# A change to a kernel

A Trainium2 kernel in raw Bass. Each change is traced through the code before it is run; then its result is given, and at the end why.

## The inputs

From the reference program:

~~~python
kernel_name = 'mk_adj_preln_d1_adj_256_281715'
_drawn_inputs = setup_inputs
def setup_inputs(seed: int = 0):
    np.random.seed(seed)
    _w = jnp.asarray
    def _rec_inputs():
        import jax
        import jax.numpy as jnp
        _gk = jax.random.key(seed)
        x = -0.0005207 + 1.001 * jax.random.normal(jax.random.fold_in(_gk, 1), (8192, 256), jnp.float32)
        _a = jax.random.bernoulli(jax.random.fold_in(_gk, 2), 0.00195312, (8192, 8192))
        _a = jnp.logical_or(_a, jnp.eye(8192, dtype=bool))
        _af = _a.astype(jnp.float32)
        adj = _af
        return x, adj
    x, adj = _rec_inputs()
    def _L0_gnn_setup():
        import jax, jax.numpy as jnp
        import numpy as np
        N = 8192
        F = 256
        NEG_INF = -9000000000000000.0
        ALPHA = 0.2
        THRESH = 1e-06
        key = jax.random.key(seed)
        k1, k2, k3, k4 = jax.random.split(key, 4)
        x = jax.random.normal(k1, (N, F), jnp.float32)
        h0 = jax.random.normal(k2, (N, F), jnp.float32)
        limit = float(np.sqrt(6.0 / (2 * F + 1)) * 1.414)
        a = jax.random.uniform(k3, (2 * F, 1), jnp.float32, -limit, limit)
        temp = jnp.zeros((5,), jnp.float32)
        adj = jax.random.bernoulli(k4, 0.005, (N, N)).astype(jnp.float32)
        adj = jnp.maximum(adj, jnp.eye(N, dtype=jnp.float32))
        return {'x': x, 'h0': h0, 'a': a, 'temp': temp, 'adj': adj, 'l': 1}
    _L0_gnn_all = _L0_gnn_setup()
    _L0_gnn_in = {k: v for k, v in _L0_gnn_all.items() if k in ('h0', 'a', 'temp', )}
    del _L0_gnn_all
    return {
        "x": x,
        "adj": adj,
        "L0_gnn_h0": _L0_gnn_in["h0"],
        "L0_gnn_a": _L0_gnn_in["a"],
        "L0_gnn_temp": _L0_gnn_in["temp"],
    }
def setup_inputs(seed=0):
    import zlib
    import numpy as np
    out = dict(_drawn_inputs(seed))
    spreads = {'L0_gnn_temp': (0.0, 0.8)}
    factors = {}
    for name, (base, spread) in spreads.items():
        noise = np.random.default_rng([zlib.crc32(name.encode()), seed]).standard_normal(out[name].shape)
        drawn = base * np.exp(spread * noise) if base else spread * noise
        out[name] = jnp.asarray(drawn.astype(out[name].dtype))
    for name, factor in factors.items():
        out[name] = (out[name] * factor).astype(out[name].dtype)
    return out
~~~

## The kernel

This version passes the check below.

~~~python
import concourse.bass as bass
from concourse import mybir
from contextlib import ExitStack
def graph_attention_layer(nc, x, adj, h0, a, temp, out):
    F32, F16, BF16 = mybir.dt.float32, mybir.dt.float16, mybir.dt.bfloat16
    ALU = mybir.AluOpType
    ACT = mybir.ActivationFunctionType
    AX = mybir.AxisListType
    P = 128
    N, F = x.shape
    TILES = N // P
    GROUP = 1024
    GPT = N // GROUP
    QPG = GROUP // P
    BODY = 3
    STEPS = BODY * GPT
    TURNS = TILES // BODY
    END = TILES * GPT - (TURNS - 1) * STEPS
    V_SLOTS = 12
    GROUPS = TILES * GPT
    CHUNK = 2 * GROUP
    CPT = N // CHUNK
    ADJ_SLOTS = 4
    PAIR_SLOTS = 4
    XG = 8
    NXG = TILES // XG
    BLK = 4
    NBLK = TILES // BLK
    ALPHA, EPS, THRESH = 0.2, 1e-5, 1e-6
    H_SCALE = 2.0 ** 11
    U_SCALE = 2.0 ** 15
    FEAT_SCALE = 2.0 ** 10
    HI_LAG = 2
    SPLIT_LAG = GPT + 3
    STORE_LAG = SPLIT_LAG + 4
    BY_SCALAR = (3,)
    E1_AT = 5
    E2_AT = 6
    MM_LAG = 3
    hs_dram = nc.dram_tensor("hs_scratch", (TILES, P, F), F32, kind="Internal").ap()
    ut_dram = nc.dram_tensor("ut_scratch", (TILES * GPT, P, 2 * GROUP), F16, kind="Internal").ap()
    fh_dram = nc.dram_tensor("feat_pair_scratch", (TILES, P, 2 * F), F16, kind="Internal").ap()
    ft_dram = nc.dram_tensor("feat_scratch", (TILES, P, F + 1), F32, kind="Internal").ap()
    x_t = x.rearrange("(t p) f -> t p f", p=P)
    h0_t = h0.rearrange("(t p) f -> t p f", p=P)
    out_t = out.rearrange("(t p) f -> t p f", p=P)
    adj_t = adj.rearrange("(t p) (g c) -> t g p c", p=P, c=GROUP)
    ctx = ExitStack()
    with ctx:
        def sb(name, shape, dt=F32):
            return ctx.enter_context(nc.sbuf_tensor(name, shape, dt))
        def pb(name, shape):
            return ctx.enter_context(nc.psum_tensor(name, shape, F32))
        def sem(name):
            return ctx.enter_context(nc.semaphore(name))
        rows = sb("rows", [P, 2, N])
        row_b, row_q = rows[:, 0, :], rows[:, 1, :]
        work = sb("work", [P, V_SLOTS + ADJ_SLOTS, GROUP])
        adj_sb = work[:, V_SLOTS:V_SLOTS + ADJ_SLOTS, :]
        xpair = sb("xpair", [P, TILES, 2 * F], F16)
        pair = sb("pair", [P, PAIR_SLOTS, 2, GROUP], F16)
        junk = sb("junk", [P, CHUNK], BF16)
        pu = sb("pu", [P, F])
        hrow = sb("hrow", [P, F + 1])
        fpair = sb("fpair", [P, 2 * F], F16)
        ident = sb("ident", [P, P])
        neg_ident = sb("neg_ident", [P, P], F16)
        c_all = sb("c_all", [P, TILES])
        vs = sb("vs", [P, BODY, GPT])
        sq_part = sb("sq_part", [P, BODY, CPT])
        small = sb("small", [P, 40])
        vsum, wden = small[:, 0:1], small[:, 1:2]
        rnorm = [small[:, 32 + i:33 + i] for i in range(BODY)]
        rbias = [small[:, 35 + i:36 + i] for i in range(BODY)]
        two_sq, s_row = small[:, 6:8], small[:, 8:9]
        gmax, ngmax, ngmax_q, gmax_c = (small[:, 9 + i:10 + i] for i in range(4))
        sig = small[:, 13:18]
        c1, nc3, m2s, k0, k_a, k_i = (small[:, 18 + i:19 + i] for i in range(6))
        om1, om0 = small[:, 24:25], small[:, 25:26]
        sq_sum = small[:, 26:27]
        acol = small[:, 28:32]
        acc = [pb(f"acc{i}", [P, 2 * F]) for i in range(BODY)]
        ps_t = [pb(f"ps_t{i}", [P, GROUP]) for i in range(2)]
        ps_f1 = pb("ps_f1", [P, TILES])
        xs = work[:, :, :].rearrange("p a (t f) -> p (a t) f", f=F)
        stats = row_b[:, 0:TILES * 6].rearrange("p (t s) -> p t s", s=6)
        mv = row_b[:, TILES * 6:TILES * 8].rearrange("p (t s) -> p t s", s=2)
        ve, rstd, ytmp, hsc, nbias = (row_b[:, TILES * (8 + i):TILES * (9 + i)] for i in range(5))
        gblk = pu[:, 0:NBLK]
        h_t = [pair[:, i, :, :].rearrange("p a c -> p (a c)").bitcast(F32) for i in range(2)]
        a2_wide = hrow[:, 0:F].rearrange("p (k m) -> p k m", m=P)
        fx = rows[:, :, :].rearrange("p a n -> p (a n)").bitcast(F16).rearrange("p (t f) -> p t f", f=2 * F)
        ut_sb = work[:, :, :].rearrange("p a n -> p (a n)").bitcast(F16).rearrange("p (s c) -> p s c", c=4 * GROUP)
        ep = pair[:, :, :, :].rearrange("p s a c -> p (s a c)").bitcast(F32)[:, 0:8 * (F + 4)].rearrange(
            "p (s k f) -> p s k f", s=2, f=F + 4)
        names = """res_done pool_waited scratch_out id_done acol_in temp_in stats_done aggr_done ve_done sd_done rstd_chain nb_done relu_done
            split_done ht_ps ht_sb f2_ps f1_done f2_sb blk_max gm_chain row_done c_done a2_done
            sig_e coef_chain t_done v_done den_chain r_done norm_done sq_done tr_done hi_done lo_v lo_s
            mm_done e1_done pu_done pool_chain feat_done hs_in mm2_done e3_done
            out_done out_chain""".split()
        S = {n: sem(n) for n in names}
        x_in = [sem(f"x_in{i}") for i in range(NXG)]
        adj_in = [sem(f"adj_in{i}") for i in range(ADJ_SLOTS)]
        ut_out = [sem(f"ut_out{i}") for i in range(PAIR_SLOTS)]
        PAIRS = TILES // 2
        UT_SLOTS = 8
        QPT = GPT // 2
        ut_in = [sem(f"ut_in{i}") for i in range(UT_SLOTS)]
        fx_in = [sem(f"fx_in{i}") for i in range(NXG)]
        ep_in = [sem(f"ep_in{i}") for i in range(2)]
        o_out = [sem(f"o_out{i}") for i in range(2)]
        HS_STORED = 16 * NXG
        def wait_lo(eng, u, m):
            t, g = BODY * u + m // GPT, m % GPT
            by_s = [i for i in range(g + 1) if i in BY_SCALAR]
            if g in BY_SCALAR:
                eng.wait_ge(S["lo_s"], len(BY_SCALAR) * t + len(by_s))
            else:
                eng.wait_ge(S["lo_v"], (GPT - len(BY_SCALAR)) * t + g + 1 - len(by_s))
        HS_STORED = 16 * NXG
        POOL_OPS = 10
        def turns(eng, step, lag):
            for k in range(STEPS):
                step(0, k, True)
            with eng.Fori(1, TURNS) as u:
                for k in range(STEPS):
                    step(u, k, False)
            for k in range(STEPS, END + lag):
                step(TURNS - 1, k, False)
        def exists(m, first):
            return (m >= 0 or not first) and m < END
        block = ctx.enter_context(nc.Block())
        @block.sync
        def _(sp):
            for g in range(NXG):
                sp.dma_start(xs[:, g * XG:(g + 1) * XG, :],
                             x_t[g * XG:(g + 1) * XG].rearrange("t p f -> p t f")).then_inc(x_in[g], 16)
            for g in range(NXG):
                sp.wait_ge(S["relu_done"], XG * (g + 1))
                sp.dma_start(hs_dram[g * XG:(g + 1) * XG].rearrange("t p f -> p t f"),
                             xs[:, g * XG:(g + 1) * XG, :]).then_inc(S["scratch_out"], 16)
            sp.wait_ge(S["scratch_out"], HS_STORED)
            sp.wait_ge(S["split_done"], 2 * NBLK)
            sp.wait_ge(S["ht_ps"], NBLK)
            for g in range(ADJ_SLOTS):
                sp.dma_start(adj_sb[:, g, :], adj_t[0, g]).then_inc(adj_in[g], 16)
            def step(u, k, first):
                if k < END and not (first and k < ADJ_SLOTS):
                    sp.wait_ge(S["v_done"], STEPS * u + k - ADJ_SLOTS + 1)
                    sp.dma_start(adj_sb[:, k % ADJ_SLOTS, :], adj_t[BODY * u + k // GPT, k % GPT])\
                        .then_inc(adj_in[k % ADJ_SLOTS], 16)
                m = k - STORE_LAG
                if exists(m, first):
                    wait_lo(sp, u, m)
                    sp.dma_start(ut_dram[STEPS * u + m], pair[:, m % PAIR_SLOTS].rearrange("p a c -> p (a c)"))\
                        .then_inc(ut_out[m % PAIR_SLOTS], 16)
                m = k - 2 * GPT
                if exists(m, first) and k % GPT == 3:
                    t = BODY * u + m // GPT
                    sp.wait_ge(S["scratch_out"], HS_STORED + 32 * t)
                    sp.dma_start(hrow[:, 0:F], hs_dram[t]).then_inc(S["hs_in"], 16)
            turns(sp, step, 2 * GPT)
            def load_fx(g):
                if g == 0:
                    sp.wait_ge(S["t_done"], GROUPS // 2)
                sp.wait_ge(S["scratch_out"], HS_STORED + 32 * XG * (g + 1))
                sp.dma_start(fx[:, g * XG:(g + 1) * XG, :],
                             fh_dram[g * XG:(g + 1) * XG].rearrange("t p f -> p t f")).then_inc(fx_in[g], 16)
            def load_ut(v, q, first):
                if not first:
                    sp.wait_ge(S["mm2_done"], UT_SLOTS * v + q - UT_SLOTS + 1)
                sp.dma_start(ut_sb[:, q, :].rearrange("p (g c) -> p g c", g=2),
                             ut_dram[bass.ds(2 * GPT * v + 2 * q, 2)].rearrange("g p c -> p g c"))\
                    .then_inc(ut_in[q], 16)
            def load_ep(v, par, first):
                t = 2 * v + par
                if not first:
                    sp.wait_ge(S["out_done"], t - 1)
                for i, src in enumerate((x_t[t], h0_t[t])):
                    sp.dma_start(ep[:, par, i, 0:F], src).then_inc(ep_in[par], 16)
                sp.dma_start(ep[:, par, 2, 0:F + 1], ft_dram[t]).then_inc(ep_in[par], 16)
            def store_out(v, par):
                sp.wait_ge(S["out_done"], 2 * v + par + 1)
                sp.dma_start(out_t[2 * v + par], ep[:, par, 3, 0:F]).then_inc(o_out[par], 16)
            sp.wait_ge(S["tr_done"], GROUPS)
            sp.wait_ge(S["sq_done"], GROUPS // 2)
            for i in range(PAIR_SLOTS):
                sp.wait_ge(ut_out[i], 16 * GROUPS // PAIR_SLOTS)
            for q in range(QPT):
                load_fx(2 * q)
                if q < QPT - 1:
                    load_fx(2 * q + 1)
                load_ut(0, q, True)
            load_fx(NXG - 1)
            sp.wait_ge(S["mm_done"], GROUPS)
            load_ep(0, 0, True)
            for q in range(QPT, 2 * QPT):
                load_ut(0, q, True)
            load_ep(0, 1, True)
            with sp.Fori(1, PAIRS) as v:
                for par in range(2):
                    for q in range(QPT):
                        load_ut(v, par * QPT + q, False)
                    load_ep(v, par, False)
                    store_out(v - 1, par)
            for par in range(2):
                store_out(PAIRS - 1, par)
            for par in range(2):
                sp.wait_ge(o_out[par], 16 * PAIRS)
        @block.gpsimd
        def _(pool):
            pool.memset(ident[:, :], 0.0).then_inc(S["id_done"], 1)
            pool.wait_ge(S["id_done"], 1)
            pool.affine_select(out=ident[:, :], in_=ident[:, :], compare_op=ALU.not_equal, fill=1.0, base=0,
                               pattern=[[-1, P]], channel_multiplier=1).then_inc(S["id_done"], 1)
            pool.wait_ge(S["id_done"], 2)
            pool.tensor_scalar(neg_ident[:, :], ident[:, :], -1.0, None, ALU.mult).then_inc(S["id_done"], 1)
            pool.wait_ge(S["coef_chain"], 7)
            def wait(semaphore, value):
                pool.wait_ge(semaphore, value)
                pool.sem_inc(S["pool_waited"], 1)
            def epilogue(t, par, first):
                def then(op, i):
                    op.then_inc(S["pool_chain"], 1)
                    wait(S["pool_chain"], POOL_OPS * t + i)
                wait(S["sq_done"], CPT * (t + 1))
                then(pool.tensor_tensor(two_sq, sq_part[:, par, 0:2], sq_part[:, par, 2:4], ALU.add), 1)
                then(pool.tensor_tensor(sq_sum, two_sq[:, 0:1], two_sq[:, 1:2], ALU.add), 2)
                wait(S["hs_in"], 16 * (t + 1))
                then(pool.tensor_scalar(hrow[:, F:F + 1], sq_sum, 0.5, None, ALU.mult), 3)
                then(pool.tensor_scalar(s_row, hrow[:, F:F + 1], -1.0 / H_SCALE, m2s, ALU.mult, ALU.add), 4)
                then(pool.tensor_scalar(hrow[:, 0:F], hrow[:, 0:F], s_row, None, ALU.mult), 5)
                wait(S["pu_done"], t + 1)
                then(pool.tensor_tensor(hrow[:, 0:F], hrow[:, 0:F], pu[:, :], ALU.add), 6)
                then(pool.tensor_scalar(pu[:, :], hrow[:, 0:F], THRESH, -THRESH, ALU.min, ALU.max), 7)
                then(pool.tensor_tensor(hrow[:, 0:F], hrow[:, 0:F], pu[:, :], ALU.subtract), 8)
                then(pool.tensor_scalar(pu[:, :], hrow[:, 0:F], FEAT_SCALE, None, ALU.mult), 9)
                if not first:
                    wait(S["scratch_out"], HS_STORED + 32 * t)
                then(pool.tensor_copy(fpair[:, 0:F], pu[:, :]), 10)
                pool.tensor_tensor(fpair[:, F:2 * F], pu[:, :], fpair[:, 0:F], ALU.subtract)\
                    .then_inc(S["feat_done"], 1)
            for t in range(BODY):
                epilogue(t, t, t == 0)
            with pool.Fori(1, TURNS) as u:
                for par in range(BODY):
                    epilogue(BODY * u + par, par, False)
            epilogue(TILES - 1, (TILES - 1) % BODY, False)
        @block.scalar
        def _(act):
            act.dma_start(acol, a.rearrange("(w p) o -> p (w o)", p=P), allow_slow_non_contiguous=True)\
                .then_inc(S["acol_in"], 16)
            act.dma_start(sig, temp.partition_broadcast(P)).then_inc(S["temp_in"], 16)
            act.wait_ge(S["ve_done"], 1)
            act.activation(rstd, ve, ACT.Sqrt).then_inc(S["sd_done"], 1)
            act.wait_ge(S["nb_done"], 1)
            def f2_out(b):
                act.wait_ge(S["f2_ps"], b + 1)
                act.activation(row_q[:, b * BLK * P:(b + 1) * BLK * P], acc[b % 2][:, :], ACT.Copy,
                               scale=1.0 / H_SCALE).then_inc(S["f2_sb"], 1)
            for t in range(TILES):
                act.activation(xs[:, t, :], xs[:, t, :], ACT.Relu, bias=nbias[:, t:t + 1],
                               scale=hsc[:, t:t + 1]).then_inc(S["relu_done"], 1)
                if t % BLK == BLK - 1 and t >= 3 * BLK:
                    f2_out(t // BLK - 3)
            for b in range(NBLK - 3, NBLK):
                f2_out(b)
            act.wait_ge(S["gm_chain"], 4)
            act.wait_ge(S["f2_sb"], NBLK)
            for c in range(CPT):
                cs = slice(c * CHUNK, (c + 1) * CHUNK)
                act.activation(row_b[:, cs], row_q[:, cs], ACT.Exp, bias=ngmax).then_inc(S["row_done"], 1)
                act.wait_ge(S["row_done"], 2 * c + 1)
                act.activation(row_q[:, cs], row_q[:, cs], ACT.Exp, bias=ngmax_q, scale=ALPHA)\
                    .then_inc(S["row_done"], 1)
                if c == 0:
                    act.wait_ge(S["f1_done"], NBLK)
                    act.activation(c_all[:, :], ps_f1[:, :], ACT.Exp, bias=gmax_c,
                                   scale=(1.0 - ALPHA) / H_SCALE).then_inc(S["c_done"], 1)
            act.wait_ge(S["temp_in"], 16)
            act.activation(sig, sig, ACT.Exp, scale=-1.0).then_inc(S["sig_e"], 1)
            def high(u, k, first):
                act.wait_ge(S["tr_done"], STEPS * u + k + 1)
                if not (first and k < PAIR_SLOTS):
                    act.wait_ge(S["mm_done"], STEPS * u + k - PAIR_SLOTS + 1)
                    act.wait_ge(ut_out[k % PAIR_SLOTS],
                                16 * (STEPS // PAIR_SLOTS * u + k // PAIR_SLOTS))
                act.activation(pair[:, k % PAIR_SLOTS, 0, :], ps_t[k % 2][:, :], ACT.Copy).then_inc(S["hi_done"], 1)
            def step(u, k, first):
                par, ck = (k // GPT) % BODY, (k % GPT) // 2
                s0 = k // 2 * 2 % V_SLOTS
                chunk = work[:, s0:s0 + 2, :].rearrange("p a c -> p (a c)")
                t, c = BODY * u + k // GPT, STEPS // 2 * u + k // 2
                if k < END and k % 2 == 0:
                    if k % GPT == 0:
                        act.wait_ge(S["r_done"], t + 1)
                    act.activation(chunk, chunk, ACT.Identity, bias=rbias[par], scale=rnorm[par])\
                        .then_inc(S["norm_done"], 1)
                if k < END and k % 2 == 1:
                    act.wait_ge(S["norm_done"], c + 1)
                    if k % GPT == 1 and not (first and k < BODY * GPT):
                        act.wait_ge(S["pool_chain"], POOL_OPS * (t - BODY) + 1)
                    if not (first and k == 1):
                        act.wait_ge(S["sq_done"], c)
                    act.activation(junk[:, :], chunk, ACT.Square, scale=1.0 / U_SCALE,
                                   accum_out=sq_part[:, par, ck:ck + 1]).then_inc(S["sq_done"], 1)
                m = k - HI_LAG - 1
                if exists(m, first) and m % GPT in BY_SCALAR:
                    act.wait_ge(S["res_done"], len(BY_SCALAR) * (BODY * u + m // GPT) + BY_SCALAR.index(m % GPT) + 1)
                    act.activation(pair[:, m % PAIR_SLOTS, 1, :], ps_t[m % 2][:, :], ACT.Copy).then_inc(S["lo_s"], 1)
                m = k - HI_LAG
                if exists(m, first):
                    high(u, m, first)
                m = k - 2 * GPT
                if exists(m, first) and k % GPT == 0:
                    t = BODY * u + m // GPT
                    act.wait_ge(S["feat_done"], t + 1)
                    act.dma_start(fh_dram[t], fpair[:, :]).then_inc(S["scratch_out"], 16)
                    act.dma_start(ft_dram[t], hrow[:, :]).then_inc(S["scratch_out"], 16)
                m = k - GPT
                if exists(m, first) and k % GPT == E1_AT:
                    t = BODY * u + m // GPT
                    act.wait_ge(S["mm_done"], GPT * (t + 1))
                    if not (first and t == 0):
                        act.wait_ge(S["feat_done"], t)
                    act.activation(pu[:, :], acc[m // GPT % BODY][:, F:2 * F], ACT.Copy,
                                   scale=1.0 / (U_SCALE * H_SCALE)).then_inc(S["e1_done"], 1)
            turns(act, step, GPT + 1)
            def phase2(v, par):
                t = 2 * v + par
                act.wait_ge(S["mm2_done"], QPT * (t + 1))
                if not (isinstance(t, int) and t == 0):
                    act.wait_ge(S["out_done"], t)
                act.activation(pu[:, :], acc[par][:, F:2 * F], ACT.Copy,
                               scale=1.0 / (U_SCALE * FEAT_SCALE)).then_inc(S["e3_done"], 1)
            act.wait_ge(S["feat_done"], TILES)
            phase2(0, 0)
            phase2(0, 1)
            with act.Fori(1, PAIRS) as v:
                phase2(v, 0)
                phase2(v, 1)
        @block.vector
        def _(dve):
            dve.wait_ge(S["acol_in"], 16)
            for k in range(2):
                dve.tensor_copy(a2_wide[:, k, :], acol[:, 2 + k:3 + k].to_broadcast([P, P]))\
                    .then_inc(S["a2_done"], 1)
            for g in range(NXG):
                dve.wait_ge(x_in[g], 16)
                for t in range(g * XG, (g + 1) * XG):
                    dve.bn_stats(stats[:, t, :], xs[:, t, :]).then_inc(S["stats_done"], 1)
            dve.wait_ge(S["stats_done"], TILES)
            for t in range(TILES):
                dve.bn_aggr(mv[:, t, :], stats[:, t, :]).then_inc(S["aggr_done"], 1)
            dve.wait_ge(S["aggr_done"], TILES)
            dve.tensor_scalar(ve, mv[:, :, 1], EPS, None, ALU.add).then_inc(S["ve_done"], 1)
            dve.wait_ge(S["sd_done"], 1)
            done = [0]
            def then(name, op):
                done[0] += 1
                op.then_inc(S[name], 1)
                dve.wait_ge(S[name], done[0])
            then("rstd_chain", dve.reciprocal(rstd, rstd))
            then("rstd_chain", dve.tensor_tensor(ytmp, rstd, rstd, ALU.mult))
            then("rstd_chain", dve.tensor_tensor(ytmp, ytmp, ve, ALU.mult))
            then("rstd_chain", dve.tensor_scalar(ytmp, ytmp, -0.5 * H_SCALE, 1.5 * H_SCALE, ALU.mult, ALU.add))
            then("rstd_chain", dve.tensor_tensor(hsc, rstd, ytmp, ALU.mult))
            dve.scalar_tensor_tensor(nbias, mv[:, :, 0], -1.0, hsc, ALU.mult, ALU.mult).then_inc(S["nb_done"], 1)
            def split_h(b):
                ts = slice(b * BLK, (b + 1) * BLK)
                dve.wait_ge(S["relu_done"], BLK * (b + 1))
                dve.tensor_copy(xpair[:, ts, 0:F], xs[:, ts, :]).then_inc(S["split_done"], 1)
                dve.wait_ge(S["split_done"], 2 * b + 1)
                dve.tensor_tensor(xpair[:, ts, F:2 * F], xs[:, ts, :], xpair[:, ts, 0:F], ALU.subtract)\
                    .then_inc(S["split_done"], 1)
            for b in range(NBLK):
                dve.wait_ge(S["ht_ps"], b + 1)
                if b >= 2:
                    dve.wait_ge(S["f1_done"], b - 1)
                dve.tensor_copy(h_t[b % 2], ps_t[b % 2][:, :]).then_inc(S["ht_sb"], 1)
                split_h(b)
                if b >= 2:
                    dve.wait_ge(S["f2_sb"], b - 1)
                    dve.reduce_max(gblk[:, b - 2:b - 1], row_q[:, (b - 2) * BLK * P:(b - 1) * BLK * P], AX.X)\
                        .then_inc(S["blk_max"], 1)
            for b in range(NBLK - 2, NBLK):
                dve.wait_ge(S["f2_sb"], b + 1)
                dve.reduce_max(gblk[:, b:b + 1], row_q[:, b * BLK * P:(b + 1) * BLK * P], AX.X)\
                    .then_inc(S["blk_max"], 1)
            dve.wait_ge(S["blk_max"], NBLK)
            done[0] = 0
            then("gm_chain", dve.reduce_max(gmax, gblk, AX.X))
            then("gm_chain", dve.tensor_scalar(ngmax, gmax, -1.0, None, ALU.mult))
            then("gm_chain", dve.tensor_scalar(ngmax_q, gmax, -ALPHA, None, ALU.mult))
            then("gm_chain", dve.tensor_scalar(gmax_c, gmax, 1.0 - ALPHA, None, ALU.mult))
            dve.wait_ge(S["sig_e"], 1)
            done[0] = 0
            then("coef_chain", dve.tensor_scalar(sig, sig, 1.0, None, ALU.add))
            then("coef_chain", dve.reciprocal(sig, sig))
            then("coef_chain", dve.tensor_scalar(m2s, sig[:, 2:3], -1.0 / H_SCALE, 1.0 / H_SCALE, ALU.mult, ALU.add))
            then("coef_chain", dve.tensor_scalar(nc3, sig[:, 3:4], -1.0, None, ALU.mult))
            then("coef_chain", dve.tensor_copy(c1, sig[:, 1:2]))
            then("coef_chain", dve.tensor_scalar(om1, sig[:, 1:2], -1.0, 1.0, ALU.mult, ALU.add))
            then("coef_chain", dve.tensor_scalar(om0, sig[:, 0:1], -1.0, 1.0, ALU.mult, ALU.add))
            then("coef_chain", dve.tensor_tensor(k0, om1, om0, ALU.mult))
            then("coef_chain", dve.tensor_tensor(k_a, om1, sig[:, 0:1], ALU.mult))
            dve.wait_ge(S["c_done"], 1)
            dve.wait_ge(S["scratch_out"], 16 * NXG)
            def step(u, k, first):
                par, g = (k // GPT) % BODY, k % GPT
                t = BODY * u + k // GPT
                slot = k % V_SLOTS
                if k < END and k % 2 == 0:
                    cs = slice(g * GROUP, g * GROUP + CHUNK)
                    if first and k < GPT:
                        dve.wait_ge(S["row_done"], g + 2)
                    if not (first and k < V_SLOTS):
                        dve.wait_ge(S["tr_done"], STEPS * u + k - V_SLOTS + 2)
                        dve.wait_ge(S["sq_done"], STEPS // 2 * u + (k - V_SLOTS) // 2 + 1)
                    dve.scalar_tensor_tensor(work[:, slot:slot + 2, :].rearrange("p a c -> p (a c)"), row_b[:, cs],
                                             c_all[:, bass.ds(t, 1)], row_q[:, cs], ALU.mult, ALU.max)\
                        .then_inc(S["t_done"], 1)
                    dve.wait_ge(S["t_done"], STEPS // 2 * u + k // 2 + 1)
                if k < END:
                    dve.wait_ge(adj_in[k % ADJ_SLOTS], 16 * (STEPS // ADJ_SLOTS * u + k // ADJ_SLOTS + 1))
                    dve.scalar_tensor_tensor(work[:, slot, :], adj_sb[:, k % ADJ_SLOTS, :], 0.0, work[:, slot, :],
                                             ALU.is_gt, ALU.mult, accum_out=vs[:, par, g:g + 1])\
                        .then_inc(S["v_done"], 1)
                if k < END and g == GPT - 1:
                    chain = S["den_chain"]
                    dve.wait_ge(S["v_done"], STEPS * u + k + 1)
                    dve.reduce_sum(vsum, vs[:, par, :], AX.X).then_inc(chain, 1)
                    dve.wait_ge(chain, 3 * t + 1)
                    dve.tensor_scalar(rbias[par], vsum, 0.0, U_SCALE / N, ALU.is_equal, ALU.mult).then_inc(chain, 1)
                    dve.wait_ge(chain, 3 * t + 2)
                    dve.scalar_tensor_tensor(wden, vsum, 1.0 / U_SCALE, rbias[par], ALU.mult, ALU.add)\
                        .then_inc(chain, 1)
                    dve.wait_ge(chain, 3 * t + 3)
                    dve.reciprocal(rnorm[par], wden).then_inc(S["r_done"], 1)
                m = k - SPLIT_LAG
                if exists(m, first) and m % GPT not in BY_SCALAR:
                    dve.wait_ge(S["hi_done"], STEPS * u + m + 1)
                    dve.tensor_tensor(pair[:, m % PAIR_SLOTS, 1, :], ps_t[m % 2][:, :], pair[:, m % PAIR_SLOTS, 0, :],
                                      ALU.subtract).then_inc(S["lo_v"], 1)
                m = k - 2 * GPT
                if exists(m, first) and g == E2_AT:
                    finish_pu(BODY * u + m // GPT, m // GPT % BODY, U_SCALE * H_SCALE, "e1_done", "pu_done")
            def finish_pu(t, par, scale, ready, done_name):
                dve.wait_ge(S[ready], t + 1)
                dve.scalar_tensor_tensor(pu[:, :], acc[par][:, 0:F], 1.0 / scale, pu[:, :], ALU.mult, ALU.add)\
                    .then_inc(S[done_name], 1)
            turns(dve, step, 2 * GPT)
            def phase2(v, par, first):
                t = 2 * v + par
                xt, h0t, ft, o = (ep[:, par, i, 0:F] for i in range(4))
                rowsum = ep[:, par, 2, F:F + 1]
                chain = S["out_chain"]
                def then(op, i):
                    op.then_inc(chain, 1)
                    dve.wait_ge(chain, 5 * t + i)
                dve.wait_ge(ep_in[par], 48 * (v + 1))
                then(dve.scalar_tensor_tensor(k_i, rowsum, c1, k_a, ALU.mult, ALU.add), 1)
                dve.wait_ge(S["e3_done"], t + 1)
                then(dve.scalar_tensor_tensor(pu[:, :], acc[par][:, 0:F], 1.0 / (U_SCALE * FEAT_SCALE), pu[:, :],
                                              ALU.mult, ALU.add), 2)
                if not first:
                    dve.wait_ge(o_out[par], 16 * v)
                then(dve.scalar_tensor_tensor(ft, pu[:, :], nc3, ft, ALU.mult, ALU.add), 3)
                then(dve.scalar_tensor_tensor(o, pu[:, :], c1, xt, ALU.mult, ALU.add), 4)
                then(dve.scalar_tensor_tensor(o, ft, k_i, o, ALU.mult, ALU.add), 5)
                dve.scalar_tensor_tensor(o, h0t, k0, o, ALU.mult, ALU.add).then_inc(S["out_done"], 1)
            phase2(0, 0, True)
            phase2(0, 1, True)
            with dve.Fori(1, PAIRS) as v:
                phase2(v, 0, False)
                phase2(v, 1, False)
        @block.tensor
        def _(pe):
            pe.wait_ge(S["id_done"], 2)
            pe.wait_ge(S["a2_done"], 2)
            pe.wait_ge(S["id_done"], 3)
            def f2_block(b):
                pe.wait_ge(S["ht_sb"], b + 1)
                if b >= 2:
                    pe.wait_ge(S["f2_sb"], b - 1)
                for k in range(2):
                    last = pe.matmul(acc[b % 2][:, :], a2_wide[:, k, :], h_t[b % 2][:, k * BLK * P:(k + 1) * BLK * P],
                                     start=(k == 0), stop=(k == 1))
                last.then_inc(S["f2_ps"], 1)
                for i in range(BLK):
                    for k in range(2):
                        c0 = (k * BLK + i) * P
                        last = pe.matmul(ps_f1[:, b * BLK + i:b * BLK + i + 1], h_t[b % 2][:, c0:c0 + P],
                                         acol[:, k:k + 1], start=(k == 0), stop=(k == 1))
                last.then_inc(S["f1_done"], 1)
            for b in range(NBLK):
                pe.wait_ge(S["relu_done"], BLK * (b + 1))
                if b >= 2:
                    pe.wait_ge(S["ht_sb"], b - 1)
                for k in range(2):
                    for i in range(BLK):
                        c0 = (k * BLK + i) * P
                        last = pe.transpose(ps_t[b % 2][:, c0:c0 + P], xs[:, b * BLK + i, k * P:(k + 1) * P], ident[:, :])
                last.then_inc(S["ht_ps"], 1)
                if b >= 1:
                    f2_block(b - 1)
            f2_block(NBLK - 1)
            pe.wait_ge(S["c_done"], 1)
            pe.wait_ge(S["split_done"], 2 * NBLK)
            def products(bank, high, low, feats, start, stop):
                whole = lambda stop: pe.matmul(bank[:, :], high, feats, start=start, stop=stop)
                half = lambda: pe.matmul(bank[:, 0:F], low, feats[:, 0:F], start=False, stop=False)
                if stop:
                    half()
                    return whole(True)
                whole(False)
                return half()
            def step(u, k, first):
                if k < END:
                    if k % 2 == 0:
                        pe.wait_ge(S["norm_done"], STEPS // 2 * u + k // 2 + 1)
                    if not (first and k < 2):
                        wait_lo(pe, u, k - 2)
                    for q in range(QPG):
                        last = pe.matmul(ps_t[k % 2][:, q * P:(q + 1) * P], work[:, k % V_SLOTS, q * P:(q + 1) * P],
                                         ident[:, :], is_transpose=True, start=(q % 4 == 0), stop=(q % 4 == 3))
                    last.then_inc(S["tr_done"], 1)
                m = k - 1
                if exists(m, first) and m % GPT in BY_SCALAR:
                    pe.wait_ge(S["hi_done"], STEPS * u + m + 1)
                    for q in range(2):
                        qs = slice(q * 4 * P, (q + 1) * 4 * P)
                        last = pe.matmul(ps_t[m % 2][:, qs], neg_ident[:, :], pair[:, m % PAIR_SLOTS, 0, qs],
                                         start=False, stop=True, skip_group_check=True)
                    last.then_inc(S["res_done"], 1)
                m = k - MM_LAG
                if exists(m, first):
                    par, g = m // GPT % BODY, m % GPT
                    wait_lo(pe, u, m)
                    if g == 0 and not (first and m < BODY * GPT):
                        pe.wait_ge(S["pu_done"], BODY * u + m // GPT - BODY + 1)
                    for q in range(QPG):
                        j = g * QPG + q
                        last = products(acc[par], pair[:, m % PAIR_SLOTS, 0, q * P:(q + 1) * P],
                                        pair[:, m % PAIR_SLOTS, 1, q * P:(q + 1) * P], xpair[:, j, :],
                                        j == 0, j == TILES - 1)
                    last.then_inc(S["mm_done"], 1)
            turns(pe, step, MM_LAG)
            def phase2(v, par, first):
                t = 2 * v + par
                for q in range(QPT):
                    slot = par * QPT + q
                    if first and par == 0:
                        pe.wait_ge(fx_in[2 * q], 16)
                        pe.wait_ge(fx_in[2 * q + 1], 16)
                    if q == 0:
                        if first:
                            pe.wait_ge(S["pu_done"], TILES)
                        else:
                            pe.wait_ge(S["out_done"], t - 1)
                    pe.wait_ge(ut_in[slot], 16 * (v + 1))
                    for i in range(2 * QPG):
                        j = q * 2 * QPG + i
                        c0 = (i // QPG) * 2 * GROUP + (i % QPG) * P
                        last = products(acc[par], ut_sb[:, slot, c0:c0 + P], ut_sb[:, slot, c0 + GROUP:c0 + GROUP + P],
                                        fx[:, j, :], j == 0, j == TILES - 1)
                    last.then_inc(S["mm2_done"], 1)
            phase2(0, 0, True)
            phase2(0, 1, True)
            with pe.Fori(1, PAIRS) as v:
                phase2(v, 0, False)
                phase2(v, 1, False)
def kernel(x, adj, L0_gnn_h0, L0_gnn_a, L0_gnn_temp):
    import numpy as _np
    import concourse.bacc as _bacc
    from concourse import mybir as _mybir
    from concourse.bass_utils import run_bass_kernel_spmd as _run
    nc = _bacc.Bacc("TRN2", target_bir_lowering=False, num_devices=1, dynamic_dma_scratch_size=1024)
    given = {"x": x, "adj": adj, "h0": L0_gnn_h0, "a": L0_gnn_a, "temp": L0_gnn_temp}
    arrays, args = {}, []
    for name, value in given.items():
        v = _np.ascontiguousarray(value)
        arrays[f"in_{name}"] = v
        args.append(nc.dram_tensor(f"in_{name}", v.shape, _mybir.dt.from_np(v.dtype), kind="ExternalInput").ap())
    out = nc.dram_tensor("out_0", x.shape, _mybir.dt.float32, kind="ExternalOutput").ap()
    graph_attention_layer(nc, *args, out)
    r = _run(nc, [arrays], core_ids=[0])
    return r.results[0]["out_0"]
~~~

## The check

Each version is built for the chip and then run in the instruction-level simulator with its race detector on. The run must end, and the outputs must be finite and agree with the reference within bounds. A version can fail by a data race, a semaphore race, a deadlock, NaN or inf, wrong values, a read of memory that it has not written, or a refusal by the build. The simulator fills memory that was never written with NaN and refuses most reads of bytes that still belong to an earlier tile.

## Change 1, to the kernel above

~~~diff
--- before.py
+++ after.py
@@ -26,6 +26,8 @@
     NXG = TILES // XG
     BLK = 4
     NBLK = TILES // BLK
+    F2_LAG = 3
+    HALF = TILES // 2
     ALPHA, EPS, THRESH = 0.2, 1e-5, 1e-6
     H_SCALE = 2.0 ** 11
     U_SCALE = 2.0 ** 15
@@ -35,6 +37,9 @@
     STORE_LAG = SPLIT_LAG + 4
     BY_SCALAR = (3,)
     E1_AT = 5
+    SD_AT = 23
+    MAX_LAG = 2
+    EARLY = 2
     E2_AT = 6
     MM_LAG = 3
     hs_dram = nc.dram_tensor("hs_scratch", (TILES, P, F), F32, kind="Internal").ap()
@@ -82,11 +87,13 @@
         acc = [pb(f"acc{i}", [P, 2 * F]) for i in range(BODY)]
         ps_t = [pb(f"ps_t{i}", [P, GROUP]) for i in range(2)]
         ps_f1 = pb("ps_f1", [P, TILES])
+        gmax_ps = acc[2][:, 0:1]
         xs = work[:, :, :].rearrange("p a (t f) -> p (a t) f", f=F)
         stats = row_b[:, 0:TILES * 6].rearrange("p (t s) -> p t s", s=6)
         mv = row_b[:, TILES * 6:TILES * 8].rearrange("p (t s) -> p t s", s=2)
         ve, rstd, ytmp, hsc, nbias = (row_b[:, TILES * (8 + i):TILES * (9 + i)] for i in range(5))
         gblk = pu[:, 0:NBLK]
+        one = ident[0:1, 0:1]
         h_t = [pair[:, i, :, :].rearrange("p a c -> p (a c)").bitcast(F32) for i in range(2)]
         a2_wide = hrow[:, 0:F].rearrange("p (k m) -> p k m", m=P)
         fx = rows[:, :, :].rearrange("p a n -> p (a n)").bitcast(F16).rearrange("p (t f) -> p t f", f=2 * F)
@@ -94,7 +101,7 @@
         ep = pair[:, :, :, :].rearrange("p s a c -> p (s a c)").bitcast(F32)[:, 0:8 * (F + 4)].rearrange(
             "p (s k f) -> p s k f", s=2, f=F + 4)
         names = """res_done pool_waited scratch_out id_done acol_in temp_in stats_done aggr_done ve_done sd_done rstd_chain nb_done relu_done
-            split_done ht_ps ht_sb f2_ps f1_done f2_sb blk_max gm_chain row_done c_done a2_done
+            h_hi h_lo ht_ps ht_sb f2_ps f1_done f2_sb blk_max gm_ps row0_in gm_chain row_done c_done a2_done
             sig_e coef_chain t_done v_done den_chain r_done norm_done sq_done tr_done hi_done lo_v lo_s
             mm_done e1_done pu_done pool_chain feat_done hs_in mm2_done e3_done
             out_done out_chain""".split()
@@ -140,7 +147,7 @@
                 sp.dma_start(hs_dram[g * XG:(g + 1) * XG].rearrange("t p f -> p t f"),
                              xs[:, g * XG:(g + 1) * XG, :]).then_inc(S["scratch_out"], 16)
             sp.wait_ge(S["scratch_out"], HS_STORED)
-            sp.wait_ge(S["split_done"], 2 * NBLK)
+            sp.wait_ge(S["h_lo"], NBLK)
             sp.wait_ge(S["ht_ps"], NBLK)
             for g in range(ADJ_SLOTS):
                 sp.dma_start(adj_sb[:, g, :], adj_t[0, g]).then_inc(adj_in[g], 16)
@@ -215,6 +222,11 @@
                                pattern=[[-1, P]], channel_multiplier=1).then_inc(S["id_done"], 1)
             pool.wait_ge(S["id_done"], 2)
             pool.tensor_scalar(neg_ident[:, :], ident[:, :], -1.0, None, ALU.mult).then_inc(S["id_done"], 1)
+            for b in range(NBLK):
+                ts = slice(b * BLK, (b + 1) * BLK)
+                pool.wait_ge(S["h_hi"], b + 1)
+                pool.tensor_tensor(xpair[:, ts, F:2 * F], xs[:, ts, :], xpair[:, ts, 0:F], ALU.subtract)\
+                    .then_inc(S["h_lo"], 1)
             pool.wait_ge(S["coef_chain"], 7)
             def wait(semaphore, value):
                 pool.wait_ge(semaphore, value)
@@ -252,33 +264,50 @@
                 .then_inc(S["acol_in"], 16)
             act.dma_start(sig, temp.partition_broadcast(P)).then_inc(S["temp_in"], 16)
             act.wait_ge(S["ve_done"], 1)
-            act.activation(rstd, ve, ACT.Sqrt).then_inc(S["sd_done"], 1)
-            act.wait_ge(S["nb_done"], 1)
+            act.activation(rstd[:, 0:HALF], ve[:, 0:HALF], ACT.Sqrt).then_inc(S["sd_done"], 1)
             def f2_out(b):
                 act.wait_ge(S["f2_ps"], b + 1)
                 act.activation(row_q[:, b * BLK * P:(b + 1) * BLK * P], acc[b % 2][:, :], ACT.Copy,
                                scale=1.0 / H_SCALE).then_inc(S["f2_sb"], 1)
-            for t in range(TILES):
-                act.activation(xs[:, t, :], xs[:, t, :], ACT.Relu, bias=nbias[:, t:t + 1],
-                               scale=hsc[:, t:t + 1]).then_inc(S["relu_done"], 1)
-                if t % BLK == BLK - 1 and t >= 3 * BLK:
-                    f2_out(t // BLK - 3)
-            for b in range(NBLK - 3, NBLK):
-                f2_out(b)
+            def fix_row0(b0, b1):
+                act.wait_ge(S["f1_done"], b1)
+                act.wait_ge(S["blk_max"], b1)
+                cs = slice(b0 * BLK * P, b1 * BLK * P)
+                act.dma_start(row_q[0:1, cs], row_q[1:2, cs]).then_inc(S["row0_in"], 16)
+            for b in range(NBLK + F2_LAG):
+                if b < NBLK:
+                    for t in range(b * BLK, (b + 1) * BLK):
+                        if t % HALF == 0:
+                            act.wait_ge(S["nb_done"], t // HALF + 1)
+                        act.activation(xs[:, t, :], xs[:, t, :], ACT.Relu, bias=nbias[:, t:t + 1],
+                                       scale=hsc[:, t:t + 1]).then_inc(S["relu_done"], 1)
+                        if t == SD_AT:
+                            act.wait_ge(S["ve_done"], 2)
+                            act.activation(rstd[:, HALF:TILES], ve[:, HALF:TILES], ACT.Sqrt)\
+                                .then_inc(S["sd_done"], 1)
+                if b == NBLK:
+                    act.wait_ge(S["temp_in"], 16)
+                    act.activation(sig, sig, ACT.Exp, scale=-1.0).then_inc(S["sig_e"], 1)
+                if b >= F2_LAG:
+                    f2_out(b - F2_LAG)
+                if b == NBLK + F2_LAG - 2:
+                    fix_row0(0, NBLK * (CPT - 1) // CPT)
             act.wait_ge(S["gm_chain"], 4)
+            fix_row0(NBLK * (CPT - 1) // CPT, NBLK)
             act.wait_ge(S["f2_sb"], NBLK)
             for c in range(CPT):
                 cs = slice(c * CHUNK, (c + 1) * CHUNK)
+                if c == 0:
+                    act.wait_ge(S["row0_in"], 16)
+                if c == CPT - 1:
+                    act.wait_ge(S["row0_in"], 32)
                 act.activation(row_b[:, cs], row_q[:, cs], ACT.Exp, bias=ngmax).then_inc(S["row_done"], 1)
                 act.wait_ge(S["row_done"], 2 * c + 1)
                 act.activation(row_q[:, cs], row_q[:, cs], ACT.Exp, bias=ngmax_q, scale=ALPHA)\
                     .then_inc(S["row_done"], 1)
                 if c == 0:
-                    act.wait_ge(S["f1_done"], NBLK)
                     act.activation(c_all[:, :], ps_f1[:, :], ACT.Exp, bias=gmax_c,
-                                   scale=(1.0 - ALPHA) / H_SCALE).then_inc(S["c_done"], 1)
-            act.wait_ge(S["temp_in"], 16)
-            act.activation(sig, sig, ACT.Exp, scale=-1.0).then_inc(S["sig_e"], 1)
+                                   scale=1.0 - ALPHA).then_inc(S["c_done"], 1)
             def high(u, k, first):
                 act.wait_ge(S["tr_done"], STEPS * u + k + 1)
                 if not (first and k < PAIR_SLOTS):
@@ -343,58 +372,66 @@
         def _(dve):
             dve.wait_ge(S["acol_in"], 16)
             for k in range(2):
-                dve.tensor_copy(a2_wide[:, k, :], acol[:, 2 + k:3 + k].to_broadcast([P, P]))\
+                dve.tensor_copy(a2_wide[:, k, 1:P], acol[:, 2 + k:3 + k].to_broadcast([P, P - 1]))\
                     .then_inc(S["a2_done"], 1)
-            for g in range(NXG):
+                dve.tensor_copy(a2_wide[:, k, 0:1], acol[:, k:k + 1]).then_inc(S["a2_done"], 1)
+            def layernorm_stats(g):
+                ts = range(g * XG, (g + 1) * XG)
                 dve.wait_ge(x_in[g], 16)
-                for t in range(g * XG, (g + 1) * XG):
+                for t in ts:
                     dve.bn_stats(stats[:, t, :], xs[:, t, :]).then_inc(S["stats_done"], 1)
-            dve.wait_ge(S["stats_done"], TILES)
-            for t in range(TILES):
-                dve.bn_aggr(mv[:, t, :], stats[:, t, :]).then_inc(S["aggr_done"], 1)
-            dve.wait_ge(S["aggr_done"], TILES)
-            dve.tensor_scalar(ve, mv[:, :, 1], EPS, None, ALU.add).then_inc(S["ve_done"], 1)
-            dve.wait_ge(S["sd_done"], 1)
+                dve.wait_ge(S["stats_done"], XG * (g + 1))
+                for t in ts:
+                    dve.bn_aggr(mv[:, t, :], stats[:, t, :]).then_inc(S["aggr_done"], 1)
+            def layernorm_scales(half):
+                ts = slice(half * HALF, (half + 1) * HALF)
+                chain = S["rstd_chain"]
+                def then(op, i):
+                    op.then_inc(chain, 1)
+                    dve.wait_ge(chain, 5 * half + i)
+                dve.wait_ge(S["sd_done"], half + 1)
+                then(dve.reciprocal(rstd[:, ts], rstd[:, ts]), 1)
+                then(dve.tensor_tensor(ytmp[:, ts], rstd[:, ts], rstd[:, ts], ALU.mult), 2)
+                then(dve.tensor_tensor(ytmp[:, ts], ytmp[:, ts], ve[:, ts], ALU.mult), 3)
+                then(dve.tensor_scalar(ytmp[:, ts], ytmp[:, ts], -0.5 * H_SCALE, 1.5 * H_SCALE, ALU.mult, ALU.add), 4)
+                then(dve.tensor_tensor(hsc[:, ts], rstd[:, ts], ytmp[:, ts], ALU.mult), 5)
+                dve.scalar_tensor_tensor(nbias[:, ts], mv[:, ts, 0], -1.0, hsc[:, ts], ALU.mult, ALU.mult)\
+                    .then_inc(S["nb_done"], 1)
+            def variances(half):
+                ts = slice(half * HALF, (half + 1) * HALF)
+                dve.wait_ge(S["aggr_done"], HALF * (half + 1))
+                dve.tensor_scalar(ve[:, ts], mv[:, ts, 1], EPS, None, ALU.add).then_inc(S["ve_done"], 1)
+            def block_max(b):
+                dve.wait_ge(S["f2_sb"], b + 1)
+                dve.reduce_max(gblk[:, b:b + 1], row_q[:, b * BLK * P:(b + 1) * BLK * P], AX.X)\
+                    .then_inc(S["blk_max"], 1)
+            def h_block(b):
+                dve.wait_ge(S["ht_ps"], b + 1)
+                if b >= 2:
+                    dve.wait_ge(S["f2_ps"], b - 1)
+                dve.tensor_copy(h_t[b % 2], ps_t[b % 2][:, :]).then_inc(S["ht_sb"], 1)
+                dve.tensor_copy(xpair[:, b * BLK:(b + 1) * BLK, 0:F], xs[:, b * BLK:(b + 1) * BLK, :])\
+                    .then_inc(S["h_hi"], 1)
+                if b >= MAX_LAG:
+                    block_max(b - MAX_LAG)
+            for g in range(NXG // 2):
+                layernorm_stats(g)
+            variances(0)
+            layernorm_scales(0)
+            for b in range(EARLY):
+                for g in range(NXG // 2 * b // EARLY, NXG // 2 * (b + 1) // EARLY):
+                    layernorm_stats(NXG // 2 + g)
+                h_block(b)
+            variances(1)
+            layernorm_scales(1)
+            for b in range(EARLY, NBLK):
+                h_block(b)
             done = [0]
             def then(name, op):
                 done[0] += 1
                 op.then_inc(S[name], 1)
                 dve.wait_ge(S[name], done[0])
-            then("rstd_chain", dve.reciprocal(rstd, rstd))
-            then("rstd_chain", dve.tensor_tensor(ytmp, rstd, rstd, ALU.mult))
-            then("rstd_chain", dve.tensor_tensor(ytmp, ytmp, ve, ALU.mult))
-            then("rstd_chain", dve.tensor_scalar(ytmp, ytmp, -0.5 * H_SCALE, 1.5 * H_SCALE, ALU.mult, ALU.add))
-            then("rstd_chain", dve.tensor_tensor(hsc, rstd, ytmp, ALU.mult))
-            dve.scalar_tensor_tensor(nbias, mv[:, :, 0], -1.0, hsc, ALU.mult, ALU.mult).then_inc(S["nb_done"], 1)
-            def split_h(b):
-                ts = slice(b * BLK, (b + 1) * BLK)
-                dve.wait_ge(S["relu_done"], BLK * (b + 1))
-                dve.tensor_copy(xpair[:, ts, 0:F], xs[:, ts, :]).then_inc(S["split_done"], 1)
-                dve.wait_ge(S["split_done"], 2 * b + 1)
-                dve.tensor_tensor(xpair[:, ts, F:2 * F], xs[:, ts, :], xpair[:, ts, 0:F], ALU.subtract)\
-                    .then_inc(S["split_done"], 1)
-            for b in range(NBLK):
-                dve.wait_ge(S["ht_ps"], b + 1)
-                if b >= 2:
-                    dve.wait_ge(S["f1_done"], b - 1)
-                dve.tensor_copy(h_t[b % 2], ps_t[b % 2][:, :]).then_inc(S["ht_sb"], 1)
-                split_h(b)
-                if b >= 2:
-                    dve.wait_ge(S["f2_sb"], b - 1)
-                    dve.reduce_max(gblk[:, b - 2:b - 1], row_q[:, (b - 2) * BLK * P:(b - 1) * BLK * P], AX.X)\
-                        .then_inc(S["blk_max"], 1)
-            for b in range(NBLK - 2, NBLK):
-                dve.wait_ge(S["f2_sb"], b + 1)
-                dve.reduce_max(gblk[:, b:b + 1], row_q[:, b * BLK * P:(b + 1) * BLK * P], AX.X)\
-                    .then_inc(S["blk_max"], 1)
-            dve.wait_ge(S["blk_max"], NBLK)
-            done[0] = 0
-            then("gm_chain", dve.reduce_max(gmax, gblk, AX.X))
-            then("gm_chain", dve.tensor_scalar(ngmax, gmax, -1.0, None, ALU.mult))
-            then("gm_chain", dve.tensor_scalar(ngmax_q, gmax, -ALPHA, None, ALU.mult))
-            then("gm_chain", dve.tensor_scalar(gmax_c, gmax, 1.0 - ALPHA, None, ALU.mult))
             dve.wait_ge(S["sig_e"], 1)
-            done[0] = 0
             then("coef_chain", dve.tensor_scalar(sig, sig, 1.0, None, ALU.add))
             then("coef_chain", dve.reciprocal(sig, sig))
             then("coef_chain", dve.tensor_scalar(m2s, sig[:, 2:3], -1.0 / H_SCALE, 1.0 / H_SCALE, ALU.mult, ALU.add))
@@ -404,6 +441,15 @@
             then("coef_chain", dve.tensor_scalar(om0, sig[:, 0:1], -1.0, 1.0, ALU.mult, ALU.add))
             then("coef_chain", dve.tensor_tensor(k0, om1, om0, ALU.mult))
             then("coef_chain", dve.tensor_tensor(k_a, om1, sig[:, 0:1], ALU.mult))
+            for b in range(NBLK - MAX_LAG, NBLK):
+                block_max(b)
+            dve.wait_ge(S["blk_max"], NBLK)
+            done[0] = 0
+            then("gm_chain", dve.reduce_max(gmax, gblk, AX.X))
+            dve.wait_ge(S["gm_ps"], 1)
+            then("gm_chain", dve.tensor_scalar(ngmax, gmax_ps, -1.0, None, ALU.mult))
+            then("gm_chain", dve.tensor_scalar(ngmax_q, gmax_ps, -ALPHA, None, ALU.mult))
+            then("gm_chain", dve.tensor_scalar(gmax_c, gmax_ps, 1.0 - ALPHA, None, ALU.mult))
             dve.wait_ge(S["c_done"], 1)
             dve.wait_ge(S["scratch_out"], 16 * NXG)
             def step(u, k, first):
@@ -477,7 +523,7 @@
         @block.tensor
         def _(pe):
             pe.wait_ge(S["id_done"], 2)
-            pe.wait_ge(S["a2_done"], 2)
+            pe.wait_ge(S["a2_done"], 4)
             pe.wait_ge(S["id_done"], 3)
             def f2_block(b):
                 pe.wait_ge(S["ht_sb"], b + 1)
@@ -487,11 +533,10 @@
                     last = pe.matmul(acc[b % 2][:, :], a2_wide[:, k, :], h_t[b % 2][:, k * BLK * P:(k + 1) * BLK * P],
                                      start=(k == 0), stop=(k == 1))
                 last.then_inc(S["f2_ps"], 1)
-                for i in range(BLK):
-                    for k in range(2):
-                        c0 = (k * BLK + i) * P
-                        last = pe.matmul(ps_f1[:, b * BLK + i:b * BLK + i + 1], h_t[b % 2][:, c0:c0 + P],
-                                         acol[:, k:k + 1], start=(k == 0), stop=(k == 1))
+            def f1_block(b):
+                pe.wait_ge(S["f2_sb"], b + 1)
+                for t in range(b * BLK, (b + 1) * BLK):
+                    last = pe.matmul(ps_f1[:, t:t + 1], row_q[0:1, t * P:(t + 1) * P], one, start=True, stop=True)
                 last.then_inc(S["f1_done"], 1)
             for b in range(NBLK):
                 pe.wait_ge(S["relu_done"], BLK * (b + 1))
@@ -504,9 +549,15 @@
                 last.then_inc(S["ht_ps"], 1)
                 if b >= 1:
                     f2_block(b - 1)
+                if b > F2_LAG:
+                    f1_block(b - F2_LAG - 1)
             f2_block(NBLK - 1)
+            for b in range(NBLK - F2_LAG - 1, NBLK):
+                f1_block(b)
+            pe.wait_ge(S["gm_chain"], 1)
+            pe.matmul(gmax_ps, ident[:, 1:2].to_broadcast([P, P]), gmax, start=True, stop=True).then_inc(S["gm_ps"], 1)
             pe.wait_ge(S["c_done"], 1)
-            pe.wait_ge(S["split_done"], 2 * NBLK)
+            pe.wait_ge(S["h_lo"], NBLK)
             def products(bank, high, low, feats, start, stop):
                 whole = lambda stop: pe.matmul(bank[:, :], high, feats, start=start, stop=stop)
                 half = lambda: pe.matmul(bank[:, 0:F], low, feats[:, 0:F], start=False, stop=False)
~~~

### Trace

1. Hunks in order.
- Constants F2_LAG=3, HALF=32, SD_AT=23, MAX_LAG=2, EARLY=2.
- `gmax_ps` is a view of `acc[2]` column 0, and `one` is `ident[0:1, 0:1]`.
- Semaphore `split_done` is replaced by `h_hi` and `h_lo`; `gm_ps` and `row0_in` are new.
- Sync: the wait before the adj loads becomes `h_lo >= NBLK`.
- Pool: takes over the low half of `xpair`, reading `xs`.
- Scalar: Sqrt in halves, new loop, `fix_row0` DMAs on `row_q` partition 0, sigmoid Exp moved, c_all scale changed.
- Vector: column 0 of `a2_wide` comes from a1, layernorm runs in halves, `split_h` is gone, coefficients come before the max, and gmax is read from PSUM.
- Tensor: f1 comes from `row_q` partition 0, plus one gmax broadcast matmul; waits renamed.

2. Values of f1. The stationary `a2_wide[:, k, m]` puts column m on output partition m. Partition 0 of `acc` then gets a1·h and partitions 1..127 get a2·h. `f2_out` scales by 1/H_SCALE, so `row_q[0]` holds the true f1. `pe.matmul(ps_f1[:, t:t + 1], row_q[0:1, t * P:(t + 1) * P], one, ...)` has K=1, M=128, N=1 and gives f1 of tile t down the partitions. The c_all scale drops 1/H_SCALE to match. Each column is one start=True matmul, so the bits cleared elsewhere in the bank do no harm. The values agree.

3. Value of gmax. The maximum on partition 0 is of f1 and is wrong for this use. The stationary `ident[:, 1:2].to_broadcast([P, P])` is 1 only at k=1, so every output row is gmax of partition 1. All three gm_chain readers use `gmax_ps`, one PSUM input each, which is legal. `acc[2]` is first used otherwise in the main phase, after PE waits for `c_done`, itself after gm_chain 4. Closed.

4. Could the half schedule deadlock? NBLK=16. DVE runs stats 0..3, `variances(0)`, and waits sd_done 1, which scalar gives first. For b=0 it needs ht_ps 1, for b=1 ht_ps 2; both come from relu blocks 0 and 1 under nb_done 1. Scalar at t=23 waits ve_done 2. Before that it needed f2_out(0) and f2_out(1), that is f2_ps 2, so ht_sb 2, which h_block(1) gives before `variances(1)`. Then f2_out(2) needs ht_sb 3, after `layernorm_scales(1)`, whose sd_done 2 has already been issued. Block 8 starts at t=32 and waits nb_done 2. No cycle.

5. Middle trip b=9. PE needs relu 40, ht_sb 8, f2_block(8) needs f2_sb 7 (f2_out(6), scalar trip 9), and f1_block(5) needs f2_sb 6. DVE h_block(9) needs f2_ps 8, then block_max(7) needs f2_sb 8, given at scalar trip 10, whose relus do not depend on that maximum. Since f1 no longer reads `h_t`, the f2_ps wait covers its reuse.

6. Tail. Scalar b=16 gives sig_e, then f2_out(13). At b=17 comes f2_out(14), then `fix_row0(0, 12)` with f1_done 12 (PE b=15) and blk_max 12 (h_block(13)). At b=18 f2_out(15). DVE runs coef_chain 1..9, block_max 14 and 15, then gm_chain 1; PE answers with gm_ps after f1_block(15); gm_chain 4 follows. `done[0]` is zeroed between chains. It ends.

7. The row 0 DMAs. Old readers of `row_q[0]` are closed by f1_done and blk_max; blocks 0..11 are columns 0..6143, which are chunks 0..2. Both DMAs increment `row0_in`, and the second is issued before `act.wait_ge(S["row0_in"], 16)` at c=0. Does anything make the first complete before the second is issued? No line does. The Trainium skill's DMA page says that two DMAs in flight on one semaphore can fill each other's count, and that completion is not FIFO per issuing engine. On the chip this wait is ambiguous. Both come from one scalar queue, so a checker that treats that queue as ordered would let it through. Suspicion stays open as possible.

8. Who now reads `xs` late? Pool: `pool.tensor_tensor(xpair[:, ts, F:2 * F], xs[:, ts, :], xpair[:, ts, 0:F], ...)` then `h_lo`. Its input `h_hi` comes from DVE after ht_ps, so the read of xs and the high half is sound. `xs` is a view of `work`: 16 slots of 1024, four tiles each. Slots 0 and 1 are tiles 0..7, blocks 0 and 1. Waits on `h_lo` stand in two places: sync before the adj loads and PE before `step`.

9. First main write: DVE at k=0 issues `scalar_tensor_tensor(work[:, slot:slot + 2, :]...)` over slots 0 and 1. Its preceding waits are c_done 1, scratch_out 128 and row_done 2. Tested one by one for a path from Pool's read:
- scratch_out counts sync stores that follow only relu_done, issued before sync waits on `h_lo`.
- c_done and row_done come from scalar, which waited on gm_chain, f1_done, blk_max, f2_sb and row0_in; none depends on `h_lo`.
- gm_ps and f1_done come from PE before its `pe.wait_ge(S["h_lo"], NBLK)`.
- coef_chain is awaited by Pool, the opposite direction. id_done precedes the Pool loop.

`adj_in[0]`, which does follow `h_lo`, is waited on only after this write has been issued. Earlier, DVE performed the split itself and waited on relevant increments; that ordering left with `split_h`.

10. Is it a true conflict? Pool reads blocks 0 and 1 of `xs`, DVE overwrites the same bytes, on two engines with no semaphore between them. A slow Pool would subtract from attention scores instead of h. From k=2 on, the adj_in waits carry `h_lo`, so only this first write is exposed. Scalar and PE touch these slots later through r_done and norm_done and are unaffected. Pool's write of `xpair` is covered for PE by its `h_lo` wait.

11. Weighing. The unordered Pool read against the DVE write of `work` slots 0 and 1 exists on every schedule for a happens-before check. The shared `row0_in` count is met slightly earlier but depends on how same-queue DMAs are treated. Values and liveness hold. The forecast is a data race, with a semaphore race as the second candidate.

Verdict before the run: it fails with a data race (chance of passing: 6 in 100).

### Result

The version failed with a semaphore race.

~~~text
SemaphoreRace: Activation (I-1384) waits for semaphore $122 row0_in >= 16, which can be met by Activation (I-1375) (incremented it to 16) and also by Activation (I-1381) (incremented it to 32): on hardware the wait may pass after either.
~~~

## Trying a fix

Step 7 found it: I-1384 is the wait for `row0_in >= 16`; I-1375 and I-1381 are the two `fix_row0` DMAs, reaching 16 and 32. Waiting before the second is issued separates them. Step 9's unordered Pool read also needs an `h_lo` wait on Vector.

~~~diff
--- before.py
+++ after.py
@@ -294,10 +294,9 @@
                     fix_row0(0, NBLK * (CPT - 1) // CPT)
             act.wait_ge(S["gm_chain"], 4)
+            act.wait_ge(S["row0_in"], 16)
             fix_row0(NBLK * (CPT - 1) // CPT, NBLK)
             act.wait_ge(S["f2_sb"], NBLK)
             for c in range(CPT):
                 cs = slice(c * CHUNK, (c + 1) * CHUNK)
-                if c == 0:
-                    act.wait_ge(S["row0_in"], 16)
                 if c == CPT - 1:
                     act.wait_ge(S["row0_in"], 32)
@@ -452,4 +451,5 @@
             then("gm_chain", dve.tensor_scalar(gmax_c, gmax_ps, 1.0 - ALPHA, None, ALU.mult))
             dve.wait_ge(S["c_done"], 1)
+            dve.wait_ge(S["h_lo"], NBLK)
             dve.wait_ge(S["scratch_out"], 16 * NXG)
             def step(u, k, first):
~~~

The second DMA is issued only after the wait for 16 has passed, so its increment can no longer meet that wait; 32 then counts both. `h_lo` at NBLK puts Pool's reads of `xs` before Vector's first write of `work`. Neither wait closes a cycle: the first DMA is already issued, and Pool's loop needs only `h_hi`. No semaphore is added. What remains is a conflict that the early stop hid. Chance of passing: 88 in 100.

The patched version passed the check.

The pass confirms that the shared `row0_in` count is now accepted; the patched version was not run on a chip. The patch cures the fault: the count of 16 belongs to the first DMA alone. It gives up the chance for the two `fix_row0` DMAs to be in flight together. The `h_lo` wait on Vector closes the path of step 9, but no run tested that line alone, so its need is not proven by a run.

## Why change 1 failed

An increment that a wait did not count is safe when ordered after the wait or after the counted increments; the second DMA's had neither order. The Trainium skill's DMA page denies completion order per issuing engine. Before the change no DMA wrote `row_q` ahead of the Exp loop; `load_fx` writes those bytes only much later.

A chip is exposed too: the Exp could read f1 in partition 0, and its in-place write meet the late DMA. Corruption is possible, not certain; not run.

The trace in hindsight. Step 7 found the place and the right rule, then softened it: "Both come from one scalar queue, so a checker that treats that queue as ordered would let it through." Nothing supported that leniency, and the page it had just cited denies completion order per issuing engine.

Step 11 then ranked the fault second, although it noted that this wait is met earlier. The code settles the order: DVE's first write to `work` needs `row_done` 2, and both increments of `row_done` follow the `row0_in` wait on scalar. The reported wait therefore comes before that write on every schedule.

The second fault, in steps 8 to 10, stands as reasoning: no printed wait of the failing version carries Pool's `h_lo` to DVE before the write at k=0. The first run stopped earlier and did not show it, and the patched version already had the wait that closes it.

To carry over. When two DMAs increment one semaphore and a wait counts only the first, check that the second's increment is ordered after that wait or after the first's increments; issuing the second after the wait does this. If both can be in flight, that wait is ambiguous even when one engine's queue issued both. A wait for the sum of both needs no order between the two. Rank that wait by where it stands in the dependency chain.
